# A change to a kernel

A Trainium2 kernel in raw Bass. Each change is traced through the code before it is run; then its result is given, and at the end why.

## The inputs

From the reference program:

~~~python
kernel_name = 'mk_cond_resid_d4_seqx_r2_3bbf1d'
~~~

The reference program's inputs, by name, type and shape:

~~~text
x: float32 [128, 128, 2048]
cond_128: float32 [128, 128]
fside_S_0: float32 [128]
L0_cond_weight: float32 [128, 32, 9]
L0_cond_c_weight: float32 [128, 128]
L1_cond_W0: float32 [128, 128]
L1_cond_b0: float32 [128]
L1_cond_W1: float32 [128, 128]
L1_cond_b1: float32 [128]
L1_cond_W2: float32 [128, 8]
L1_cond_b2: float32 [8]
L1_cond_weight: float32 [8, 128, 128, 1]
L1_cond_bias_k: float32 [8, 128]
L2_cond_weight: float32 [128, 32, 9]
L2_cond_c_weight: float32 [128, 128]
L3_cond_W0: float32 [128, 128]
L3_cond_b0: float32 [128]
L3_cond_W1: float32 [128, 128]
L3_cond_b1: float32 [128]
L3_cond_W2: float32 [128, 8]
L3_cond_b2: float32 [8]
L3_cond_weight: float32 [8, 128, 128, 1]
L3_cond_bias_k: float32 [8, 128]
~~~

## The kernel

This version passes the check below. Lines that stand in the diff are not repeated here, as marked.

~~~python
from contextlib import ExitStack
# ... lines 2 to 7 stand in the diff
P = 128
GROUPS = 4
CG = P // GROUPS
PH = 4
HALVES = 2
BANK = 512
PB = 2
CONV_BIAS, MIX1_BIAS, MIX3_BIAS, BIASES = (0, 1), 2, 6, 7
KIND_ORDER = (1, 2, 0, 3)
def conditioned_layers(nc, x, emb_t, eye, fside, conv_w, ctx_w, mlp, out):
    B, C, L = x.shape
    S = L // PH
    R = S // 2
    TAPS = conv_w[0].shape[0]
# ... lines 22 to 34 stand in the diff
        xph = [sb(f"xph{v}", [P, GROUPS, PB, S + 2]) for v in range(2)]
# ... lines 36 to 54 stand in the diff
            return room[v][:, used[v] - cols:used[v]]
        emb_sb = carve(0, B)
        eye_sb = carve(0, P)
# ... lines 58 to 76 stand in the diff
        max_ready = sem("max_ready")
        mlp_dve = sem("mlp_dve")
        bias_pe = sem("bias_pe")
        bias_ready = sem("bias_ready")
        agg_pe = sem("agg_pe")
        agg_act = sem("agg_act")
        agg_dve = sem("agg_dve")
# ... lines 84 to 91 stand in the diff
        half_ready = sem("half_ready")
        mid_ready = sem("mid_ready")
        y_ready = sem("y_ready")
        mix1_loaded = sem("mix1_loaded")
        mix3_loaded = sem("mix3_loaded")
        mix1_done = sem("mix1_done")
        xph1_ready = sem("xph1_ready")
        mix3_done = sem("mix3_done")
        out_ready = sem("out_ready")
        out_stored = [sem(f"out_stored{b}") for b in range(PB)]
        def stage0(i, j):
            return j if isinstance(i, int) and i == 0 else 8 * i - 4 + j
        def stage2(n, j):
            return 8 * n + 8 + j - (4 if isinstance(n, int) and n == PAIRS - 1 else 0)
        def pipeline(eng, step):
            step(0)
            step(1)
            with eng.Fori(2, PAIRS - 2) as i:
                step(i)
            step(PAIRS - 2)
            step(PAIRS - 1)
            step(PAIRS)
        def is_front(i):
            return not (isinstance(i, int) and i >= PAIRS)
        def is_back(i):
            return not (isinstance(i, int) and i < 1)
# ... lines 118 to 146 stand in the diff
                        sp.wait_ge(mix1_done, PB * GROUPS * n)
                    else:
                        sp.wait_ge(mix3_done, PB * n)
# ... lines 150 to 166 stand in the diff
                if has(i, 1):
                    load_mix(0, i + 1)
                if is_back(i):
                    for b in range(PB):
                        sp.wait_ge(out_ready, PB * (i - 1) + b + 1)
# ... lines 172 to 220 stand in the diff
            pe.wait_ge(filled, 1)
            for m in range(2):
                pe.matmul(psum[:, m, 0, 0:B], par[m]["w0"], emb_sb, start=True, stop=True).then_inc(mlp_pe, 1)
            for m in range(2):
                pe.wait_ge(mlp_act, 1 + m)
                pe.matmul(psum[:, m, 1, 0:B], par[m]["w1"], hid[m]["h"], start=True, stop=True).then_inc(mlp_pe, 1)
            for m in range(2):
                pe.wait_ge(mlp_act, 3 + m)
                pe.matmul(psum[:, m, 2, 0:EXPERTS], hid[m]["h1"], par[m]["w2"], start=True, stop=False)
                pe.matmul(psum[:, m, 2, 0:EXPERTS], ones[0:1, 0:B], par[m]["b2"][0:1, :], start=False,
                          stop=True).then_inc(mlp_pe, 1)
# ... lines 232 to 240 stand in the diff
                for g in range(GROUPS):
                    mm = pe.matmul(psum[CG * j:CG * (j + 1), 1, 2, B * g:B * (g + 1)],
                                   par[0]["bias_k"][0:EXPERTS, CG * g:CG * (g + 1)],
# ... lines 244 to 272 stand in the diff
            def mix1(i, b):
                for g in range(GROUPS):
                    for j in range(PH):
                        mm = pe.matmul(psum[CG * j:CG * (j + 1), b, g, :], mixw[0][:, b, CG * g:CG * (g + 1)],
                                       y[0][:, j, b, :], start=True, stop=True)
                    mm.then_inc(mix1_done, 1)
            def mix3(n, b):
                for j in range(PH):
                    mm = pe.matmul(psum[:, b, j, :], mixw[1][:, b, :], y[1][:, j, b, :], start=True, stop=True)
                mm.then_inc(mix3_done, 1)
            def step(i):
                first = isinstance(i, int) and i == 0
                second = isinstance(i, int) and i == 1
                def conv_free(stage):
# ... lines 287 to 292 stand in the diff
                if is_front(i):
                    for j in range(PH):
                        def free(pos, j=j):
# ... lines 296 to 304 stand in the diff
                        conv(0, j, free)
                if is_back(i):
                    for j in range(PH):
                        def free(pos, j=j):
                            if j == 0:
                                pe.wait_ge(dif2_ready, 4 * (i - 1) + pos + 1)
                            if j >= 2:
                                conv_free(stage2(i - 1, j))(pos)
                            elif is_front(i):
                                conv_free(stage2(i - 1, j))(pos)
                            elif pos == 0:
                                pe.wait_ge(out_ready, PB * (i - 2) + j + 1)
                        conv(1, j, free)
                if is_front(i):
                    pe.wait_ge(y_ready, stage0(i, PH - 1) + 1)
                    pe.wait_ge(mix1_loaded, 16 * PB * (i + 1))
                    for b in range(PB):
# ... lines 322 to 327 stand in the diff
                    for b in range(PB):
                        if is_front(i):
                            pe.wait_ge(xph1_ready, PB * GROUPS * i + GROUPS * (b + 1))
                        mix3(i - 1, b)
# ... lines 332 to 337 stand in the diff
                    act.wait_ge(mlp_pe, 2 * layer + m + 1)
                    nc.scalar.activation(hid[m][hout], psum[:, m, layer, 0:B], ACT.Gelu,
                                         bias=par[m][bias]).then_inc(mlp_act, 1)
            for m in range(2):
# ... lines 342 to 377 stand in the diff
                if not (isinstance(i, int) and i <= 1):
                    act.wait_ge(out_ready, PB * (i - 1))
                act.wait_ge(bias_ready, 4)
                for back in range(2):
                    if is_back(i) if back else is_front(i):
                        nc.scalar.copy(bias_now[:, back], bias_table[:, bass.ds(PB * (i - back), PB), :]
                                       ).then_inc(bias_picked, 1)
                act.wait_ge(bias_picked, 1 if isinstance(i, int) and i == 0 else
                            2 * i + (0 if isinstance(i, int) and i == PAIRS else 1))
            def step(i):
# ... lines 388 to 399 stand in the diff
                    for b in range(PB):
                        for g in range(GROUPS):
                            act.wait_ge(mix1_done, PB * GROUPS * i + GROUPS * b + g + 1)
# ... lines 403 to 408 stand in the diff
                        if not (isinstance(i, int) and i == 1):
                            act.wait_ge(out_stored[b], 16 * (i - 1))
                        nc.scalar.activation(outb[:, b, :].rearrange("p (s j) -> p j s", j=PH), psum[:, b, :, :],
                                             ACT.Identity, bias=bias_now[:, 1, b, MIX3_BIAS:MIX3_BIAS + 1]
                                             ).then_inc(out_ready, 1)
            pipeline(act, step)
        @block.vector
        def _(dve):
# ... lines 417 to 449 stand in the diff
                                        ALU.add).then_inc(bias_ready, 1)
            dve.wait_ge(bias_pe, 3)
            nc.vector.tensor_copy(bias_table[:, :, MIX3_BIAS], psum[:, 0, 2, 0:B]).then_inc(bias_ready, 1)
            dve.wait_ge(bias_pe, 4)
# ... lines 454 to 486 stand in the diff
                in0, in1, op = {0: (d[0], d[2], ALU.subtract), 1: (d[1], d[2], ALU.add),
                                2: (d[2], d[1], ALU.subtract), 3: (d[1], d[3], ALU.subtract)}[kind]
                nc.vector.tensor_tensor(dif[v][:, kind].rearrange("p g b r -> p (g b) r"), in0, in1,
# ... lines 490 to 540 stand in the diff
           L3_cond_b0, L3_cond_W1, L3_cond_b1, L3_cond_W2, L3_cond_b2, L3_cond_weight, L3_cond_bias_k):
    import numpy as np
    import concourse.bacc as bacc
    from concourse.bass_utils import run_bass_kernel_spmd
    nc = bacc.Bacc("TRN2", target_bir_lowering=False, num_devices=1)
    arrays = {}
    def give(name, a):
        a = np.ascontiguousarray(a)
        arrays[name] = a
        return nc.dram_tensor(name, a.shape, mybir.dt.from_np(a.dtype), kind="ExternalInput").ap()
    def taps(w):
        w = np.asarray(w)
        o, c, k = w.shape
        return w.reshape(o // c, c, c, k).transpose(3, 2, 0, 1)
    def experts(w):
        w = np.asarray(w)
        return w[..., 0].transpose(0, 2, 1).reshape(w.shape[0], -1)
    def col(a):
        return np.asarray(a).reshape(-1, 1)
    def row(a):
        return np.asarray(a).reshape(1, -1)
    x = np.asarray(x)
    args = {
        "x": give("x", x),
        "emb_t": give("emb_t", np.asarray(cond_128).T),
        "eye": give("eye", np.eye(x.shape[1], dtype=np.float32)),
        "fside": give("fside", col(fside_S_0)),
        "conv_w": [give("conv_w0", taps(L0_cond_weight)), give("conv_w2", taps(L2_cond_weight))],
        "ctx_w": [give("ctx_w0", np.asarray(L0_cond_c_weight).T), give("ctx_w2", np.asarray(L2_cond_c_weight).T)],
        "mlp": [
            {"w0": give("w0_1", L1_cond_W0), "b0": give("b0_1", col(L1_cond_b0)), "w1": give("w1_1", L1_cond_W1),
             "b1": give("b1_1", col(L1_cond_b1)), "w2": give("w2_1", L1_cond_W2), "b2": give("b2_1", row(L1_cond_b2)),
             "experts": give("experts_1", experts(L1_cond_weight)), "bias_k": give("bias_k_1", L1_cond_bias_k)},
            {"w0": give("w0_3", L3_cond_W0), "b0": give("b0_3", col(L3_cond_b0)), "w1": give("w1_3", L3_cond_W1),
             "b1": give("b1_3", col(L3_cond_b1)), "w2": give("w2_3", L3_cond_W2), "b2": give("b2_3", row(L3_cond_b2)),
             "experts": give("experts_3", experts(L3_cond_weight)), "bias_k": give("bias_k_3", L3_cond_bias_k)},
        ],
        "out": nc.dram_tensor("out", x.shape, F32, kind="ExternalOutput").ap(),
    }
    conditioned_layers(nc, **args)
    r = run_bass_kernel_spmd(nc, [arrays], core_ids=[0])
    return r.results[0]["out"]
~~~

## The check

Each version is built for the chip and then run in the instruction-level simulator with its race detector on. The run must end, and the outputs must be finite and agree with the reference within bounds. A version can fail by a data race, a semaphore race, a deadlock, NaN or inf, wrong values, a read of memory that it has not written, or a refusal by the build. The simulator fills memory that was never written with NaN and refuses most reads of bytes that still belong to an earlier tile. The race detector takes semaphore waits and drains, with what follows from them, as order. Queue order serves between TensorE's matmuls and transposes, except in the row-tile case below; on another engine it does not order a compute instruction's write after an earlier compute instruction's read, whatever the distance. It also counts as data races, when nothing orders them, two engines on one PSUM bank and 32-partition quadrant, reads included; two matmuls from different row tiles of one tiling mode into one bank and quadrant; and two Pool instructions in which different Q7 cores both read or both write the same 16 partitions, the cores being counted from each operand's start partition. A wait on an engine's compute instruction covers its earlier compute instructions. Most reads of SBUF or PSUM bytes last written under another tensor's name are refused, padding included.

## Change 1, to the kernel above

~~~diff
--- before.py
+++ after.py
@@ -2,6 +2,7 @@
 import concourse.bass as bass
 from concourse import mybir
 F32 = mybir.dt.float32
+BF16 = mybir.dt.bfloat16
 ALU = mybir.AluOpType
 ACT = mybir.ActivationFunctionType
 AX = mybir.AxisListType
@@ -22,13 +23,16 @@
     HALO = TAPS // 2
     PAIRS = B // PB
     EXPERTS = mlp[0]["w2"].shape[1]
+    PARTS = 3
+    ROWS = PARTS * PARTS * EXPERTS + 1
+    SPLIT = EXPERTS * P * P // P
     CHUNK = 4 * BANK
-    CHUNKS = 2 * P * P // CHUNK
+    CHUNKS = P * P // CHUNK
     assert C == P and B == P and S == BANK and PB * R == BANK and TAPS == 2 * PH + 1 and PAIRS > 4
     mix_dram = [nc.dram_tensor(f"mix_dram{m}", (B, P * P), F32).ap() for m in range(2)]
     with ExitStack() as ctx:
-        def sb(name, shape):
-            return ctx.enter_context(nc.sbuf_tensor(name, shape, F32))
+        def sb(name, shape, dtype=F32):
+            return ctx.enter_context(nc.sbuf_tensor(name, shape, dtype))
         def sem(name):
             return ctx.enter_context(nc.semaphore(name))
         xin = sb("xin", [P, PB, L])
@@ -36,19 +40,21 @@
         dif = [sb(f"dif{v}", [P, 4, GROUPS, PB, R]) for v in range(2)]
         y = [sb(f"y{v}", [P, PH, PB, S]) for v in range(2)]
         outb = sb("outb", [P, PB, L])
-        half = sb("half", [P, 2, 2, BANK])
+        half = sb("half", [P, 2, BANK])
         mid = sb("mid", [P, 2, 2, BANK])
-        wino = [sb(f"wino{v}", [P, 4, GROUPS, PH, CG]) for v in range(2)]
+        wino = [sb(f"wino{v}", [P, 4, PH, GROUPS, CG]) for v in range(2)]
         mixw = [sb(f"mixw{m}", [P, PB, P]) for m in range(2)]
         bias_table = sb("bias_table", [P, B, BIASES])
         bias_now = sb("bias_now", [P, 2, PB, BIASES])
         psum = ctx.enter_context(nc.psum_tensor("psum", [P, HALVES, 4, BANK], F32))
         blocks = [y[v][:].rearrange("p j b s -> p (j b s)")[:, 0:3 * BANK].rearrange(
-            "p (m g j o) -> p m g j o", m=3, g=GROUPS, j=PH) for v in range(2)]
+            "p (m j g o) -> p m j g o", m=3, g=GROUPS, j=PH) for v in range(2)]
         room = [y[v][:].rearrange("p j b s -> p (j b s)")[:, 3 * BANK:] for v in range(2)]
-        experts = [dif[v][:].rearrange("p k g b r -> p (k g b r)") for v in range(2)]
-        EXP_COLS = experts[0].shape[1]
-        stage_out = outb[:]
+        flat = xph[1][:].rearrange("p g b s -> p (g b s)")
+        part = [[flat[:, (2 * q + m) * SPLIT // 2:(2 * q + m + 1) * SPLIT // 2].bitcast(BF16) for m in range(2)]
+                for q in range(PARTS)]
+        rest = [mid[:, m, :, :].rearrange("p a n -> p (a n)") for m in range(2)]
+        rows = dif[1][:].rearrange("p k g b r -> p (k g b r)").bitcast(BF16)[0:ROWS, :]
         used = [0, 0]
         def carve(v, cols):
             used[v] += cols
@@ -58,19 +64,25 @@
         ones = carve(0, P)
         fside_sb = carve(0, 1)
         ctx_sb = [carve(0, P) for _ in range(2)]
+        eye16 = carve(0, P // 2).bitcast(BF16)
         par, hid = [], []
         for m in range(2):
             par.append({"w0": carve(1, P), "w1": carve(1, P), "w2": carve(1, EXPERTS), "b0": carve(1, 1),
                         "b1": carve(1, 1), "b2": carve(1, EXPERTS), "bias_k": carve(1, P)})
-            hid.append({"h": carve(0, P),
-                        "h1": carve(1, P), "logit": carve(0, EXPERTS), "nmax": carve(0, 1), "exp": carve(0, EXPERTS),
-                        "sum": carve(0, 1), "inv": carve(0, 1), "att": carve(0, EXPERTS), "att_t": carve(1, P)})
+            hid.append({"h": carve(0, P), "h1": carve(1, P), "nmax": carve(0, 1), "exp": carve(0, EXPERTS),
+                        "sum": carve(0, 1), "inv": carve(0, 1), "att": carve(0, EXPERTS), "att_t": carve(1, P),
+                        "part": [carve(0, EXPERTS // 2).bitcast(BF16) for _ in range(PARTS)],
+                        "rest": [carve(0, EXPERTS) for _ in range(PARTS - 1)], "rows": carve(0, ROWS),
+                        "rows_t": sb(f"att_rows_t{m}", [ROWS, P], BF16)})
         par_loaded = sem("par_loaded")
-        taps_loaded = sem("taps_loaded")
+        taps_loaded = [sem(f"taps_loaded{v}") for v in range(2)]
         taps_cleared = sem("taps_cleared")
-        experts_loaded = [sem(f"experts_loaded{v}") for v in range(2)]
-        wino_step = sem("wino_step")
-        wino_ready = sem("wino_ready")
+        experts_loaded = [sem(f"experts_loaded{m}") for m in range(2)]
+        parts_ready = sem("parts_ready")
+        rows_loaded = [sem(f"rows_loaded{m}") for m in range(2)]
+        wino_step = [sem(f"wino_step{v}") for v in range(2)]
+        wino_ready = [sem(f"wino_ready{v}") for v in range(2)]
+        dve_step = sem("dve_step")
         filled = sem("filled")
         mlp_pe = sem("mlp_pe")
         mlp_act = sem("mlp_act")
@@ -84,8 +96,7 @@
         agg_stored = [sem(f"agg_stored{v}") for v in range(2)]
         bias_picked = sem("bias_picked")
         x_loaded = sem("x_loaded")
-        phased_act = sem("phased_act")
-        phased_dve = sem("phased_dve")
+        phased = sem("phased")
         dif0_ready = sem("dif0_ready")
         dif2_ready = sem("dif2_ready")
         kind_done = sem("kind_done")
@@ -118,29 +129,39 @@
         def has(i, ahead):
             return not (isinstance(i, int) and i + ahead >= PAIRS)
         COPIES = [(p, g) for p in range(PH) for g in range(GROUPS)]
-        ACT_COPIES, DVE_COPIES = COPIES[:8], COPIES[8:]
+        LOTS = 2 * PH
         def phase_copy(p, g):
             dst = xph[0][CG * p:CG * (p + 1), g, :, 1:S + 1]
             src = xin[CG * g:CG * (g + 1), :, p:p + PH * (S - 1) + 1:PH]
             return dst, src
+        TAP_BLOCKS = [(p, j, m) for p in range(PH) for j in range(PH) for m in range(3)
+                      if 0 <= PH * (m - 1) + p - j + HALO < TAPS]
+        PAR_LOADS = 16 * (2 + 2 * 7 + 3)
+        ROW_LOADS = 16 * (PARTS * PARTS + 1)
         block = ctx.enter_context(nc.Block())
         @block.sync
         def _(sp):
+            for b in range(PB):
+                sp.dma_start(xin[:, b, :], x[b]).then_inc(x_loaded, 16)
             for v in range(2):
                 sp.wait_ge(taps_cleared, v + 1)
-                for p in range(PH):
-                    for j in range(PH):
-                        for m in range(3):
-                            k = PH * (m - 1) + p - j + HALO
-                            if 0 <= k < TAPS:
-                                sp.dma_start(blocks[v][CG * p:CG * (p + 1), m, :, j, :],
-                                             conv_w[v][k]).then_inc(taps_loaded, 16)
+                for p, j, m in TAP_BLOCKS:
+                    sp.dma_start(blocks[v][CG * p:CG * (p + 1), m, j, :, :],
+                                 conv_w[v][PH * (m - 1) + p - j + HALO]).then_inc(taps_loaded[v], 16)
             def load_x(n):
                 if not (isinstance(n, int) and n == 0):
-                    sp.wait_ge(phased_act, n)
-                    sp.wait_ge(phased_dve, n)
+                    sp.wait_ge(phased, n + 1)
                 for b in range(PB):
                     sp.dma_start(xin[:, b, :], x[PB * n + b]).then_inc(x_loaded, 16)
+            def store_agg(m):
+                for chunk in range(CHUNKS * m, CHUNKS * (m + 1)):
+                    sp.wait_ge(agg_act, chunk + 1)
+                    sp.wait_ge(agg_dve, chunk + 1)
+                    at = chunk * CHUNK - m * P * P
+                    sp.dma_start(mix_dram[m][:, at:at + CHUNK], outb[:, chunk % 2, :]
+                                 ).then_inc(agg_stored[chunk % 2], 16)
+                for v in range(2):
+                    sp.wait_ge(agg_stored[v], 16 * CHUNKS * (m + 1) // 2)
             def load_mix(m, n):
                 if not (isinstance(n, int) and n == 0):
                     if m == 0:
@@ -150,17 +171,9 @@
                 for b in range(PB):
                     src = mix_dram[m].rearrange("b (i o) -> b i o", i=P)
                     sp.dma_start(mixw[m][:, b, :], src[PB * n + b]).then_inc((mix1_loaded, mix3_loaded)[m], 16)
-            load_x(0)
-            for chunk in range(CHUNKS):
-                sp.wait_ge(agg_act, chunk + 1)
-                sp.wait_ge(agg_dve, chunk + 1)
-                m, at = divmod(chunk * CHUNK, P * P)
-                sp.dma_start(mix_dram[m][:, at:at + CHUNK], stage_out[:, chunk % 2, :]).then_inc(agg_stored[chunk % 2], 16)
             load_x(1)
-            for v in range(2):
-                sp.wait_ge(agg_stored[v], 16 * CHUNKS // 2)
+            store_agg(0)
             load_mix(0, 0)
-            load_mix(1, 0)
             def step(i):
                 if has(i, 2):
                     load_x(i + 2)
@@ -172,49 +185,49 @@
                         sp.dma_start(out[PB * (i - 1) + b], outb[:, b, :]).then_inc(out_stored[b], 16)
                     if has(i, 0):
                         load_mix(1, i)
+                else:
+                    store_agg(1)
+                    load_mix(1, 0)
             pipeline(sp, step)
             for b in range(PB):
                 sp.wait_ge(out_stored[b], 16 * PAIRS)
+        def weights_of(v, eng, done):
+            count = 0
+            def link(ins):
+                nonlocal count
+                count += 1
+                ins.then_inc(done, 1)
+                eng.wait_ge(done, count)
+            eng.wait_ge(par_loaded, PAR_LOADS)
+            eng.wait_ge(taps_loaded[v], 16 * len(TAP_BLOCKS))
+            before, here, after = (blocks[v][:, m].rearrange("p j g o -> p (j g o)") for m in range(3))
+            w = [wino[v][:, k].rearrange("p j g o -> p (j g o)") for k in range(4)]
+            for g in range(GROUPS):
+                link(eng.tensor_tensor(blocks[v][:, 1, :, g, :], blocks[v][:, 1, :, g, :],
+                                       eye_sb.rearrange("p (j o) -> p j o", j=PH), ALU.add))
+            link(eng.tensor_copy(w[0], before))
+            link(eng.tensor_copy(w[3], after))
+            link(eng.tensor_tensor(before, before, after, ALU.add))
+            link(eng.tensor_tensor(w[1], before, here, ALU.add))
+            link(eng.tensor_tensor(w[2], before, here, ALU.subtract))
+            link(eng.tensor_scalar(w[1], w[1], 0.5, None, ALU.mult))
+            eng.tensor_scalar(w[2], w[2], 0.5, None, ALU.mult).then_inc(wino_ready[v], 1)
         @block.gpsimd
         def _(pool):
-            pool.dma_start(emb_sb, emb_t).then_inc(par_loaded, 16)
-            pool.dma_start(eye_sb, eye).then_inc(par_loaded, 16)
-            for m in range(2):
-                for name in ("w0", "w1", "w2", "b0", "b1"):
-                    pool.dma_start(par[m][name], mlp[m][name]).then_inc(par_loaded, 16)
-                pool.dma_start(par[m]["b2"][0:1, :], mlp[m]["b2"]).then_inc(par_loaded, 16)
-                pool.dma_start(par[m]["bias_k"][0:EXPERTS, :], mlp[m]["bias_k"]).then_inc(par_loaded, 16)
-            pool.dma_start(fside_sb, fside).then_inc(par_loaded, 16)
-            for v in range(2):
-                pool.dma_start(ctx_sb[v], ctx_w[v]).then_inc(par_loaded, 16)
-            lot = 0
-            for m in range(2):
-                for at in range(0, P * P, EXP_COLS):
-                    v = lot % 2
-                    if lot >= 2:
-                        pool.wait_ge(agg_pe, (lot - 1) * EXP_COLS // CHUNK)
-                    pool.dma_start(experts[v][0:EXPERTS, :],
-                                   mlp[m]["experts"][:, at:at + EXP_COLS]).then_inc(experts_loaded[v], 16)
-                    pool.dma_start(experts[v][EXPERTS:EXPERTS + 1, :],
-                                   eye.rearrange("(a i) o -> a (i o)", a=1)[:, at:at + EXP_COLS]
-                                   ).then_inc(experts_loaded[v], 16)
-                    lot += 1
-            def middle(stage, j):
-                pool.wait_ge(half_ready, stage + 1)
-                if not (isinstance(stage, int) and stage < 2):
-                    pool.wait_ge(y_ready, stage - 1)
-                h1, h2 = half[:, j % 2, 0, :], half[:, j % 2, 1, :]
-                pool.tensor_tensor(mid[:, j % 2, 0, :], h1, h2, ALU.add).then_inc(mid_ready, 1)
-                pool.tensor_tensor(mid[:, j % 2, 1, :], h1, h2, ALU.subtract).then_inc(mid_ready, 1)
-            def step(i):
-                if is_front(i):
-                    for j in range(PH):
-                        middle(stage0(i, j), j)
-                if is_back(i):
-                    for j in range(PH):
-                        middle(stage2(i - 1, j), j)
-            pipeline(pool, step)
-        PAR_LOADS = 16 * (2 + 2 * 7 + 3)
+            for m in range(2):
+                pool.wait_ge(parts_ready, m + 1)
+                if m == 1:
+                    pool.wait_ge(agg_pe, CHUNKS)
+                for qa in range(PARTS):
+                    for qe in range(PARTS):
+                        at = (PARTS * qa + qe) * EXPERTS
+                        pool.dma_start(rows[at:at + EXPERTS, :].rearrange("k (q c) -> k q c", c=SPLIT),
+                                       part[qe][m].rearrange("(k q) c -> k q c", k=EXPERTS)
+                                       ).then_inc(rows_loaded[m], 16)
+                pool.dma_start(rows[ROWS - 1:ROWS, :].rearrange("a (i o) -> a i o", i=P),
+                               eye16.rearrange("(a i) o -> a i o", a=1)).then_inc(rows_loaded[m], 16)
+                if m == 0:
+                    weights_of(1, pool, wino_step[1])
         @block.tensor
         def _(pe):
             pe.wait_ge(par_loaded, PAR_LOADS)
@@ -232,9 +245,10 @@
             for m in range(2):
                 pe.wait_ge(mlp_dve, 1 + m)
                 pe.transpose(psum[0:EXPERTS, m, 3, 0:B], hid[m]["att"], eye_sb).then_inc(mlp_pe, 1)
+                pe.transpose(psum[0:ROWS, m, 3, B:2 * B], hid[m]["rows"], eye_sb).then_inc(mlp_pe, 1)
             for v in range(2):
                 pe.matmul(psum[:, v, 0, 0:B], ctx_sb[v], emb_sb, start=True, stop=True).then_inc(bias_pe, 1)
-            pe.wait_ge(mlp_dve, 4)
+            pe.wait_ge(mlp_dve, 6)
             pe.matmul(psum[:, 0, 2, 0:B], par[1]["bias_k"][0:EXPERTS, :], hid[1]["att_t"][0:EXPERTS, :],
                       start=True, stop=True).then_inc(bias_pe, 1)
             for j in range(PH):
@@ -244,29 +258,29 @@
                                    hid[0]["att_t"][0:EXPERTS, :], start=True, stop=True)
             mm.then_inc(bias_pe, 1)
             pe.wait_ge(bias_ready, 4)
-            chunk = 0
-            for m in range(2):
-                for at in range(0, P * P, EXP_COLS):
-                    lot = m * (P * P // EXP_COLS) + at // EXP_COLS
-                    pe.wait_ge(experts_loaded[lot % 2], 32 * (lot // 2 + 1))
-                    for c in range(0, EXP_COLS, CHUNK):
-                        if chunk >= 2:
-                            pe.wait_ge(agg_act, chunk - 1)
-                            pe.wait_ge(agg_dve, chunk - 1)
-                        for k in range(4):
-                            mm = pe.matmul(psum[:, chunk % 2, k, :], hid[m]["att_t"][0:EXPERTS + 1, :],
-                                           experts[lot % 2][0:EXPERTS + 1, c + k * BANK:c + (k + 1) * BANK],
-                                           start=True, stop=True)
-                        mm.then_inc(agg_pe, 1)
-                        chunk += 1
-            pe.wait_ge(agg_act, CHUNKS)
-            pe.wait_ge(agg_dve, CHUNKS)
-            pe.wait_ge(wino_ready, 2)
+            def aggregate(m, half_free):
+                pe.wait_ge(rows_loaded[m], ROW_LOADS)
+                for c in range(CHUNKS):
+                    chunk = m * CHUNKS + c
+                    if c < 2:
+                        half_free(c)
+                    else:
+                        pe.wait_ge(agg_act, chunk - 1)
+                        pe.wait_ge(agg_dve, chunk - 1)
+                    for k in range(4):
+                        at = c * CHUNK + k * BANK
+                        mm = pe.matmul(psum[:, c % 2, k, :], hid[m]["rows_t"][:], rows[:, at:at + BANK],
+                                       start=True, stop=True)
+                    mm.then_inc(agg_pe, 1)
+                pe.wait_ge(agg_act, (m + 1) * CHUNKS)
+                pe.wait_ge(agg_dve, (m + 1) * CHUNKS)
+            aggregate(0, lambda c: None)
+            pe.wait_ge(wino_ready[0], 1)
             def conv(v, j, free):
                 for pos, kind in enumerate(KIND_ORDER):
                     free(pos)
                     for g in range(GROUPS):
-                        mm = pe.matmul(psum[CG * g:CG * (g + 1), j % 2, kind, :], wino[v][:, kind, g, j, :],
+                        mm = pe.matmul(psum[CG * g:CG * (g + 1), j % 2, kind, :], wino[v][:, kind, j, g, :],
                                        dif[v][:, kind, g, :, :].rearrange("p b r -> p (b r)"),
                                        start=True, stop=True)
                     mm.then_inc(kind_done, 1)
@@ -287,6 +301,8 @@
                     def free(pos):
                         if pos == 0:
                             pe.wait_ge(half_ready, stage - 1)
+                        if pos == 1:
+                            pe.wait_ge(mid_ready, 2 * (stage - 1))
                         if pos == 2:
                             pe.wait_ge(y_ready, stage - 1)
                     return free
@@ -296,9 +312,7 @@
                             if j == 0:
                                 pe.wait_ge(dif0_ready, 4 * i + pos + 1)
                             if j < 2 and pos == 0 and not first:
-                                if second:
-                                    pe.wait_ge(xph1_ready, GROUPS * (j + 1))
-                                else:
+                                if not second:
                                     pe.wait_ge(out_ready, PB * (i - 2) + j + 1)
                             if j >= 2:
                                 conv_free(stage0(i, j))(pos)
@@ -322,6 +336,9 @@
                         if is_back(i):
                             pe.wait_ge(y_ready, stage2(i - 1, 2 + b) + 1)
                         mix1(i, b)
+                    if not is_back(i):
+                        aggregate(1, lambda c: pe.wait_ge(xph1_ready, GROUPS * (c + 1)))
+                        pe.wait_ge(wino_ready[1], 1)
                 if is_back(i):
                     pe.wait_ge(y_ready, stage2(i - 1, PH - 1) + 1)
                     pe.wait_ge(mix3_loaded, 16 * PB * i)
@@ -332,6 +349,19 @@
             pipeline(pe, step)
         @block.scalar
         def _(act):
+            for m in range(2):
+                act.dma_start(rest[m], mlp[m]["experts"].rearrange("k (q c) -> (k q) c", c=SPLIT)
+                              ).then_inc(experts_loaded[m], 16)
+                if m == 0:
+                    act.dma_start(emb_sb, emb_t).then_inc(par_loaded, 16)
+                    act.dma_start(eye_sb, eye).then_inc(par_loaded, 16)
+                for name in ("w0", "w1", "w2", "b0", "b1"):
+                    act.dma_start(par[m][name], mlp[m][name]).then_inc(par_loaded, 16)
+                act.dma_start(par[m]["b2"][0:1, :], mlp[m]["b2"]).then_inc(par_loaded, 16)
+                act.dma_start(par[m]["bias_k"][0:EXPERTS, :], mlp[m]["bias_k"]).then_inc(par_loaded, 16)
+            act.dma_start(fside_sb, fside).then_inc(par_loaded, 16)
+            for v in range(2):
+                act.dma_start(ctx_sb[v], ctx_w[v]).then_inc(par_loaded, 16)
             act.wait_ge(par_loaded, PAR_LOADS)
             for layer, (bias, hout) in enumerate((("b0", "h"), ("b1", "h1"))):
                 for m in range(2):
@@ -342,36 +372,35 @@
                 act.wait_ge(max_ready, 1 + m)
                 nc.scalar.activation(hid[m]["exp"], psum[:, m, 2, 0:EXPERTS], ACT.Exp, bias=hid[m]["nmax"],
                                      accum_out=hid[m]["sum"]).then_inc(mlp_act, 1)
-            for chunk in range(CHUNKS):
-                act.wait_ge(agg_pe, chunk + 1)
-                if chunk >= 2:
-                    act.wait_ge(agg_stored[chunk % 2], 16 * (chunk // 2))
-                nc.scalar.copy(stage_out[:, chunk % 2, 0:2 * BANK].rearrange("p (k n) -> p k n", k=2),
-                               psum[:, chunk % 2, 0:2, :]).then_inc(agg_act, 1)
-            def copy_lot(n, lot):
+            def stage_agg(m):
+                for chunk in range(CHUNKS * m, CHUNKS * (m + 1)):
+                    act.wait_ge(agg_pe, chunk + 1)
+                    if chunk >= 2:
+                        act.wait_ge(agg_stored[chunk % 2], 16 * (chunk // 2))
+                    nc.scalar.copy(outb[:, chunk % 2, 0:2 * BANK].rearrange("p (k n) -> p k n", k=2),
+                                   psum[:, chunk % 2, 0:2, :]).then_inc(agg_act, 1)
+            def copy_lot(n, lot, last=LOTS - 1):
                 if lot == 0:
                     act.wait_ge(x_loaded, 16 * PB * (n + 1))
                     if not (isinstance(n, int) and n == 0):
                         act.wait_ge(dif0_ready, 4 * n)
-                size = len(ACT_COPIES) // PH
-                for p, g in ACT_COPIES[lot * size:(lot + 1) * size]:
+                size = len(COPIES) // LOTS
+                for p, g in COPIES[lot * size:(lot + 1) * size]:
                     dst, src = phase_copy(p, g)
                     c = nc.scalar.copy(dst, src)
-                if lot == PH - 1:
-                    c.then_inc(phased_act, 1)
-            def halves(v, stage, j):
+                if lot == last:
+                    c.then_inc(phased, 1)
+            def half_of(v, stage, j):
                 act.wait_ge(kind_done, 4 * stage + 1)
                 if not (isinstance(stage, int) and stage < 2):
                     act.wait_ge(mid_ready, 2 * (stage - 1))
                 for b in range(PB):
-                    nc.scalar.activation(half[:, j % 2, 0, b * R:(b + 1) * R], psum[:, j % 2, 1, b * R:(b + 1) * R],
-                                         ACT.Identity, bias=bias_now[:, v, b, CONV_BIAS[v]:CONV_BIAS[v] + 1])
-                act.wait_ge(kind_done, 4 * stage + 2)
-                nc.scalar.copy(half[:, j % 2, 1, :], psum[:, j % 2, 2, :]).then_inc(half_ready, 1)
-            act.wait_ge(bias_ready, 4)
-            act.wait_ge(filled, 2)
+                    a = nc.scalar.activation(half[:, j % 2, b * R:(b + 1) * R], psum[:, j % 2, 1, b * R:(b + 1) * R],
+                                             ACT.Identity, bias=bias_now[:, v, b, CONV_BIAS[v]:CONV_BIAS[v] + 1])
+                a.then_inc(half_ready, 1)
             for lot in range(PH):
-                copy_lot(0, lot)
+                copy_lot(0, lot, PH - 1)
+            stage_agg(0)
             def pick_biases(i):
                 if is_back(i):
                     act.wait_ge(xph1_ready, PB * GROUPS * i)
@@ -388,12 +417,17 @@
                 pick_biases(i)
                 if is_front(i):
                     for j in range(PH):
-                        halves(0, stage0(i, j), j)
+                        half_of(0, stage0(i, j), j)
                         if has(i, 1):
                             copy_lot(i + 1, j)
                 if is_back(i):
                     for j in range(PH):
-                        halves(1, stage2(i - 1, j), j)
+                        half_of(1, stage2(i - 1, j), j)
+                        if has(i, 1):
+                            copy_lot(i + 1, PH + j)
+                else:
+                    for j in range(PH):
+                        copy_lot(1, PH + j)
                 if is_front(i):
                     if is_back(i):
                         act.wait_ge(dif2_ready, 4 * i)
@@ -403,6 +437,8 @@
                             nc.scalar.activation(xph[1][:, g, b, 1:S + 1], psum[:, b, g, :], ACT.Identity,
                                                  bias=bias_now[:, 0, b, MIX1_BIAS + g:MIX1_BIAS + g + 1]
                                                  ).then_inc(xph1_ready, 1)
+                    if not is_back(i):
+                        stage_agg(1)
                 if is_back(i):
                     for b in range(PB):
                         act.wait_ge(mix3_done, PB * (i - 1) + b + 1)
@@ -417,33 +453,52 @@
             chain = [0]
             def link(ins):
                 chain[0] += 1
-                ins.then_inc(wino_step, 1)
-                dve.wait_ge(wino_step, chain[0])
+                ins.then_inc(dve_step, 1)
+                dve.wait_ge(dve_step, chain[0])
             for v in range(2):
-                nc.vector.memset(blocks[v].rearrange("p m g j o -> p (m g j o)"), 0.0).then_inc(taps_cleared, 1)
-            nc.vector.memset(ones, 1.0)
-            for m in range(2):
-                last = nc.vector.memset(hid[m]["att_t"][0:EXPERTS + 1, :], 1.0)
-            last.then_inc(filled, 1)
-            for v in range(2):
+                nc.vector.memset(blocks[v].rearrange("p m j g o -> p (m j g o)"), 0.0).then_inc(taps_cleared, 1)
+            nc.vector.memset(ones, 1.0).then_inc(filled, 1)
+            def clear_edges(v):
                 edge = xph[v][:].rearrange("p g b s -> p (g b) s")
-                nc.vector.memset(edge[:, :, 0:1], 0.0)
-                last = nc.vector.memset(edge[:, :, S + 1:S + 2], 0.0)
-            last.then_inc(filled, 1)
-            dve.wait_ge(filled, 2)
+                link(nc.vector.memset(edge[:, :, 0:1], 0.0))
+                link(nc.vector.memset(edge[:, :, S + 1:S + 2], 0.0))
+            clear_edges(0)
+            for m in range(2):
+                link(nc.vector.memset(hid[m]["rows"], 1.0))
+            def split(m):
+                dve.wait_ge(experts_loaded[m], 16)
+                for q in range(PARTS - 1):
+                    link(nc.vector.tensor_copy(part[q][m], rest[m]))
+                    link(nc.vector.tensor_tensor(rest[m], rest[m], part[q][m], ALU.subtract))
+                nc.vector.tensor_copy(part[PARTS - 1][m], rest[m]).then_inc(parts_ready, 1)
+            dve.wait_ge(par_loaded, PAR_LOADS)
+            link(nc.vector.tensor_copy(eye16, eye_sb))
+            split(0)
             for m in range(2):
                 dve.wait_ge(mlp_pe, 5 + m)
                 nc.vector.tensor_reduce(hid[m]["nmax"], psum[:, m, 2, 0:EXPERTS], AX.X, ALU.max,
                                         negate=True).then_inc(max_ready, 1)
             for m in range(2):
+                h = hid[m]
                 dve.wait_ge(mlp_act, 5 + m)
-                link(nc.vector.reciprocal(hid[m]["inv"], hid[m]["sum"]))
-                nc.vector.tensor_scalar(hid[m]["att"], hid[m]["exp"], hid[m]["inv"], None,
-                                        ALU.mult).then_inc(mlp_dve, 1)
-            for m in range(2):
-                dve.wait_ge(mlp_pe, 7 + m)
+                link(nc.vector.reciprocal(h["inv"], h["sum"]))
+                link(nc.vector.tensor_scalar(h["att"], h["exp"], h["inv"], None, ALU.mult))
+                left = h["att"]
+                for q in range(PARTS):
+                    link(nc.vector.tensor_copy(h["part"][q], left))
+                    if q < PARTS - 1:
+                        link(nc.vector.tensor_tensor(h["rest"][q], left, h["part"][q], ALU.subtract))
+                        left = h["rest"][q]
+                for qa in range(PARTS):
+                    for qe in range(PARTS):
+                        at = (PARTS * qa + qe) * EXPERTS
+                        last = nc.vector.tensor_copy(h["rows"][:, at:at + EXPERTS], h["part"][qa])
+                last.then_inc(mlp_dve, 1)
+            for m in range(2):
+                dve.wait_ge(mlp_pe, 8 + 2 * m)
                 nc.vector.tensor_copy(hid[m]["att_t"][0:EXPERTS, :],
                                       psum[0:EXPERTS, m, 3, 0:B]).then_inc(mlp_dve, 1)
+                nc.vector.tensor_copy(hid[m]["rows_t"][:], psum[0:ROWS, m, 3, B:2 * B]).then_inc(mlp_dve, 1)
             for v in range(2):
                 dve.wait_ge(bias_pe, v + 1)
                 nc.vector.tensor_scalar(bias_table[:, :, CONV_BIAS[v]], psum[:, v, 0, 0:B], fside_sb, None,
@@ -454,33 +509,14 @@
             nc.vector.tensor_copy(
                 bias_table[:, :, MIX1_BIAS:MIX1_BIAS + GROUPS].rearrange("p b g -> p g b"),
                 psum[:, 1, 2, :].rearrange("p (g b) -> p g b", g=GROUPS)).then_inc(bias_ready, 1)
-            for chunk in range(CHUNKS):
-                dve.wait_ge(agg_pe, chunk + 1)
-                if chunk >= 2:
-                    dve.wait_ge(agg_stored[chunk % 2], 16 * (chunk // 2))
-                nc.vector.tensor_copy(stage_out[:, chunk % 2, 2 * BANK:4 * BANK].rearrange("p (k n) -> p k n", k=2),
-                                      psum[:, chunk % 2, 2:4, :]).then_inc(agg_dve, 1)
-            taps_each = sum(0 <= PH * (m - 1) + p - j + HALO < TAPS
-                            for p in range(PH) for j in range(PH) for m in range(3))
-            for v in range(2):
-                dve.wait_ge(taps_loaded, 16 * taps_each * 2)
-                before, here, after = (blocks[v][:, m].rearrange("p g j o -> p g (j o)") for m in range(3))
-                w = [wino[v][:, k].rearrange("p g j o -> p g (j o)") for k in range(4)]
-                for g in range(GROUPS):
-                    link(nc.vector.tensor_tensor(here[:, g], here[:, g], eye_sb, ALU.add))
-                link(nc.vector.tensor_copy(w[0], before))
-                link(nc.vector.tensor_copy(w[3], after))
-                link(nc.vector.tensor_tensor(before, before, after, ALU.add))
-                link(nc.vector.tensor_tensor(w[1], before, here, ALU.add))
-                link(nc.vector.tensor_tensor(w[2], before, here, ALU.subtract))
-                link(nc.vector.tensor_scalar(w[1], w[1], 0.5, None, ALU.mult))
-                nc.vector.tensor_scalar(w[2], w[2], 0.5, None, ALU.mult).then_inc(wino_ready, 1)
-            def copy_in(n):
-                dve.wait_ge(x_loaded, 16 * PB * (n + 1))
-                for p, g in DVE_COPIES:
-                    dst, src = phase_copy(p, g)
-                    c = nc.vector.tensor_copy(dst, src)
-                c.then_inc(phased_dve, 1)
+            def stage_agg(m):
+                for chunk in range(CHUNKS * m, CHUNKS * (m + 1)):
+                    dve.wait_ge(agg_pe, chunk + 1)
+                    if chunk >= 2:
+                        dve.wait_ge(agg_stored[chunk % 2], 16 * (chunk // 2))
+                    nc.vector.tensor_copy(outb[:, chunk % 2, 2 * BANK:4 * BANK].rearrange("p (k n) -> p k n", k=2),
+                                          psum[:, chunk % 2, 2:4, :]).then_inc(agg_dve, 1)
+            weights_of(0, dve, wino_step[0])
             def sums(v, kind, ready):
                 a = xph[v][:].rearrange("p g b s -> p (g b) s")
                 d = [a[:, :, q:q + 2 * R - 1:2] for q in range(4)]
@@ -490,51 +526,64 @@
                                         op).then_inc(ready, 1)
             def outputs(v, stage, j):
                 o = y[v][:, j]
+                h, u, w = half[:, j % 2, :], mid[:, j % 2, 0, :], mid[:, j % 2, 1, :]
+                k0, k2, k3 = (psum[:, j % 2, k, :] for k in (0, 2, 3))
+                dve.wait_ge(kind_done, 4 * stage + 2)
+                dve.wait_ge(half_ready, stage + 1)
+                if not (isinstance(stage, int) and stage < 2):
+                    dve.wait_ge(y_ready, stage - 1)
+                nc.vector.tensor_tensor(u, k2, h, ALU.add).then_inc(mid_ready, 1)
+                nc.vector.tensor_tensor(w, h, k2, ALU.subtract).then_inc(mid_ready, 1)
                 dve.wait_ge(kind_done, 4 * stage + 3)
                 dve.wait_ge(mid_ready, 2 * stage + 1)
-                nc.vector.tensor_tensor(o[:, :, 0:S:2], psum[:, j % 2, 0, :].rearrange("p (b r) -> p b r", b=PB),
-                                        mid[:, j % 2, 0, :].rearrange("p (b r) -> p b r", b=PB), ALU.add)
+                nc.vector.tensor_tensor(o[:, :, 0:S:2], k0.rearrange("p (b r) -> p b r", b=PB),
+                                        u.rearrange("p (b r) -> p b r", b=PB), ALU.add)
                 dve.wait_ge(kind_done, 4 * stage + 4)
                 dve.wait_ge(mid_ready, 2 * stage + 2)
-                nc.vector.tensor_tensor(o[:, :, 1:S:2], mid[:, j % 2, 1, :].rearrange("p (b r) -> p b r", b=PB),
-                                        psum[:, j % 2, 3, :].rearrange("p (b r) -> p b r", b=PB),
-                                        ALU.subtract).then_inc(y_ready, 1)
-            copy_in(0)
-            dve.wait_ge(phased_act, 1)
-            dve.wait_ge(phased_dve, 1)
-            dve.wait_ge(agg_pe, CHUNKS)
+                nc.vector.tensor_tensor(o[:, :, 1:S:2], w.rearrange("p (b r) -> p b r", b=PB),
+                                        k3.rearrange("p (b r) -> p b r", b=PB), ALU.subtract).then_inc(y_ready, 1)
+            dve.wait_ge(x_loaded, 16 * PB)
+            for p, g in COPIES[len(COPIES) // 2:]:
+                dst, src = phase_copy(p, g)
+                last = nc.vector.tensor_copy(dst, src)
+            last.then_inc(phased, 1)
+            stage_agg(0)
+            dve.wait_ge(phased, 2)
             for kind in KIND_ORDER:
                 sums(0, kind, dif0_ready)
-            dve.wait_ge(dif0_ready, 4)
-            copy_in(1)
+            split(1)
+            def first_sums2(n):
+                dve.wait_ge(xph1_ready, PB * GROUPS * (n + 1))
+                if not (isinstance(n, int) and n == 0):
+                    dve.wait_ge(kind_done, 4 * stage2(n - 1, PH - 1) + 4)
+                sums(1, KIND_ORDER[0], dif2_ready)
             def step(i):
                 if is_front(i):
                     for j in range(PH):
-                        if is_back(i):
-                            if j == 0:
-                                dve.wait_ge(xph1_ready, PB * GROUPS * i)
-                            sums(1, KIND_ORDER[j], dif2_ready)
                         if j == 0 and is_back(i):
                             dve.wait_ge(mix1_done, PB * GROUPS * i)
                         outputs(0, stage0(i, j), j)
+                        if is_back(i) and j < PH - 1:
+                            sums(1, KIND_ORDER[j + 1], dif2_ready)
                 else:
-                    dve.wait_ge(xph1_ready, PB * GROUPS * i)
-                    for kind in KIND_ORDER:
+                    for kind in KIND_ORDER[1:]:
                         sums(1, kind, dif2_ready)
-                for j in range(PH):
-                    if has(i, 1):
-                        if j == 0:
-                            dve.wait_ge(phased_act, i + 2)
-                            dve.wait_ge(phased_dve, i + 2)
-                            dve.wait_ge(kind_done, 4 * stage0(i, PH - 1) + 4)
-                        sums(0, KIND_ORDER[j], dif0_ready)
-                    if is_back(i):
+                if is_back(i):
+                    for j in range(PH):
                         if j == 0 and not (isinstance(i, int) and i == 1):
                             dve.wait_ge(mix3_done, PB * (i - 1))
                         outputs(1, stage2(i - 1, j), j)
-                if has(i, 2):
-                    dve.wait_ge(dif0_ready, 4 * (i + 2))
-                    copy_in(i + 2)
+                if has(i, 1):
+                    dve.wait_ge(phased, i + 3)
+                    dve.wait_ge(kind_done, 4 * stage0(i, PH - 1) + 4)
+                    for kind in KIND_ORDER:
+                        sums(0, kind, dif0_ready)
+                if is_front(i):
+                    if not is_back(i):
+                        stage_agg(1)
+                        dve.wait_ge(rows_loaded[1], ROW_LOADS)
+                        clear_edges(1)
+                    first_sums2(i)
             pipeline(dve, step)
 def kernel(x, cond_128, fside_S_0, L0_cond_weight, L0_cond_c_weight, L1_cond_W0, L1_cond_b0, L1_cond_W1, L1_cond_b1,
            L1_cond_W2, L1_cond_b2, L1_cond_weight, L1_cond_bias_k, L2_cond_weight, L2_cond_c_weight, L3_cond_W0,
~~~

### Trace

1. Hunks in the diff's order.
   - Setup: BF16, `PARTS`, `ROWS`, `SPLIT`, `CHUNKS = P*P//CHUNK` (now per matrix).
   - Buffers: `half` shrinks, `wino`/`blocks` are reordered. `part` lives in `xph[1]`, `rest` in `mid`, `rows` in `dif[1]`. `eye16`, `part`, `rest` and `rows` of `hid` are carved from `y[0]`; `att_rows_t{m}` is new.
   - Semaphores: per-v taps and wino, `parts_ready`, `rows_loaded`, `dve_step`, one `phased`.
   - SP: x first, then taps; `store_agg(0)` before the pipeline, `store_agg(1)` in step 0.
   - Pool: rows DMAs and `weights_of(1)`; `middle` is gone.
   - PE: an extra transpose per m, `aggregate(0)`, then `aggregate(1)` in step 0; a new `mid_ready` wait.
   - ACT: parameter DMAs, `half_of`, all later phase copies, split `stage_agg`.
   - DVE: splits, rows, `weights_of(0)`, the former Pool sums, reordered steps.

2. Sizes. `rest[m]` has 2*512 = 1024 columns and receives `SPLIT` = 128*EXPERTS columns, so EXPERTS = 8, ROWS = 73, CHUNK = 2048 and CHUNKS = 8. `part` covers 6*512 = 3072 of the 4112 columns of `xph[1]`. `rows` views 8192 fp32 columns as 16384 bf16 = P*P. Room v=0 uses 705 + 2*248 = 1201 of 2560 columns. SBUF shrinks by 4096 bytes for `half` and grows by 512 for `rows_t`. Space closes.

3. Counts on the new transposes. `mlp_pe` is 6 after the MLP, then 7 and 8 for m=0 and 9 and 10 for m=1. DVE waits `8 + 2 * m`, which fits. `mlp_dve` is 2 after the row copies, then +2 per m, so 6; PE waits 6. Banks (m,3) differ per m, so DVE reading one while PE writes the other does not collide. Row 72 of the transposed rows is the memset 1.0. Closed.

4. Do the waits close a cycle in the first trips? `phased` gets 1 from DVE and 1 from ACT for n=0, so `load_x(1)` passes at 2 and `sums(0)` at 2. In step 0 ACT does lots 0..7 of n=1, giving `phased` 3; SP `load_x(2)` and DVE both wait 3. SP then waits `mix1_done` 8 in `load_mix(0, 1)`, which PE gives before `aggregate(1)`. Pool's m=1 waits `agg_pe` 8, given by `aggregate(0)`. `aggregate(1)` waits `rows_loaded[1]` at 160, which Pool's ten DMAs give, and `xph1_ready` 4 and 8, given by ACT before `stage_agg(1)`. No cycle. `x_loaded` holds two DMAs per pair and is awaited at the full 32 per pair. Closed.

5. PSUM in the convolution: each (half, kind) is its own bank. ACT reads kind 1, DVE kinds 2, 0 and 3. Is reuse of kind 2 protected once DVE reads it for `u` and `w`? `pe.wait_ge(mid_ready, 2 * (stage - 1))` at pos 1 (kind 2) covers both reads of stage-2. `half_ready` covers kind 1 and `y_ready` covers kinds 0 and 3. `half` is rewritten after `act.wait_ge(mid_ready, 2 * (stage - 1))`. Closed. `mid[:, 1]` still holds `rest[1]` after `split(1)`, but the wait on `mid_ready` 1 in stage 0 covers DVE's earlier reads before stage 1 writes there.

6. Pool's `weights_of(1)`: operands are SBUF fp32, every step but the last is linked, and the Q7 cores keep their own partitions. Its outputs are awaited by `pe.wait_ge(wino_ready[1], 1)` at the end of PE's step 0. It also reads `eye_sb`, which was carved from `y[0]`. Position: 1536 + 128 = 1664 to 1792, in j=1, b=1 of `y[0]` (1536 to 2048). Who overwrites it? DVE's `outputs(0, 1, 1)` in step 0 writes `y[0][:, 1]`. What orders that write after Pool's read? DVE waits `kind_done`, `half_ready` and `mid_ready`. Behind `kind_done`, PE waited `wino_ready[0]`, `rows_loaded[0]`, `agg_act`, `agg_dve` and `dif0_ready`. `rows_loaded[0]` comes from DMAs issued before `weights_of(1)`; `wino_ready[1]` is awaited only after mix1. ACT and SP wait on nothing of Pool's `weights_of`. So nothing orders the pair.

7. `eye16` in the same room: 1536 + 641 = 2177 to 2241, inside j=2, b=0. Pool's m=1 DMA reads it, after `parts_ready` 2, `agg_pe` 8 and the whole of `weights_of(1)`. DVE's `outputs(0, 2, 2)` writes those columns. The only consumers of `rows_loaded[1]` are PE's `aggregate(1)`, which follows mix1 and so `pe.wait_ge(y_ready, stage0(i, PH - 1) + 1)`, and DVE after `stage_agg(1)`. Both follow all four `y[0]` writes. This read against that write is also unordered.

8. `part[qe][1]` lies in `xph[1]`, and Pool's m=1 DMAs read it. ACT in step 0 writes `xph[1][:, g, b, 1:S + 1]` after `act.wait_ge(mix1_done, ...)`. `mix1_done` depends on `y_ready` 4 and on `mix1_loaded`, which hangs on `store_agg(0)`; neither involves `rows_loaded[1]`. DVE's `clear_edges(1)` does wait for `rows_loaded[1]`, but ACT's write does not. A third unordered pair.

9. Could the DMAs be ordered by circumstance? The Trainium skill says that only the full completion semaphore tells that a DMA is done. No chain from `rows_loaded[1]` reaches ACT's writes to `xph[1][:, g, b, 1:S + 1]` or DVE's `outputs` writes to `y[0]` in step 0.

10. Source patterns: `part[qe][m].rearrange("(k q) c -> k q c", k=EXPERTS)` and `eye16.rearrange("(a i) o -> a i o", a=1)` step partitions in a non-leading dim of an SBUF side. The Trainium skill's DMA rules warn that such a pattern builds and runs but mis-addresses on the chip. How the simulator reads it is not shown. If it follows the chip, the aggregates would be wrong or the read out of bounds; if it reads flat, the data are right. This is a second possible fault, not decided by the printed lines.

11. `rows` in `dif[1]`: the m=1 DMAs overwrite after `agg_pe` 8. `sums(1, ...)` first writes `dif[1]` after `stage_agg(1)`, so after all `agg_pe`. Closed.

12. Weighing: steps 6, 7 and 8 give unordered pairs on every schedule, because no semaphore joins Pool's late reads of `y[0]` and `xph[1]` to those step 0 writes by DVE and ACT. Step 10 is possible but depends on unseen modelling. The forecast is a data race, most likely on `y[0]` or `xph[1]`.

Verdict before the run: it fails with a data race (chance of passing: 5 in 100).

### Result

The version was refused by the build.

~~~text
AssertionError: Cannot rearrange SBTensorHandle or PSumTensorHandle across different partitions
  line 629, in kernel: conditioned_layers(nc, **args)
  line 215, in conditioned_layers: @block.gpsimd
  line 225, in _: part[qe][m].rearrange("(k q) c -> k q c", k=EXPERTS)
~~~

## Trying a fix

Step 10 named the pattern: the message's `part[qe][m].rearrange("(k q) c -> k q c", k=EXPERTS)`, line 225, is its first source; `eye16` follows with the same slip. DRAM copies can regroup rows legally. Steps 6 to 8's unordered pairs, hidden by the refusal, also need waits.

~~~diff
--- before.py
+++ after.py
@@ -31,4 +31,7 @@
     assert C == P and B == P and S == BANK and PB * R == BANK and TAPS == 2 * PH + 1 and PAIRS > 4
     mix_dram = [nc.dram_tensor(f"mix_dram{m}", (B, P * P), F32).ap() for m in range(2)]
+    part_dram = [[nc.dram_tensor(f"part_dram{q}_{m}", (EXPERTS, P * P), BF16).ap() for m in range(2)]
+                 for q in range(PARTS)]
+    eye16_dram = nc.dram_tensor("eye16_dram", (P, P), BF16).ap()
     with ExitStack() as ctx:
         def sb(name, shape, dtype=F32):
@@ -80,4 +83,5 @@
         experts_loaded = [sem(f"experts_loaded{m}") for m in range(2)]
         parts_ready = sem("parts_ready")
+        parts_stored = sem("parts_stored")
         rows_loaded = [sem(f"rows_loaded{m}") for m in range(2)]
         wino_step = [sem(f"wino_step{v}") for v in range(2)]
@@ -217,4 +221,10 @@
             for m in range(2):
                 pool.wait_ge(parts_ready, m + 1)
+                for q in range(PARTS):
+                    pool.dma_start(part_dram[q][m].rearrange("k (q c) -> (k q) c", c=SPLIT),
+                                   part[q][m]).then_inc(parts_stored, 16)
+                if m == 0:
+                    pool.dma_start(eye16_dram, eye16).then_inc(parts_stored, 16)
+                pool.wait_ge(parts_stored, 16 * (PARTS * (m + 1) + 1))
                 if m == 1:
                     pool.wait_ge(agg_pe, CHUNKS)
@@ -222,9 +232,7 @@
                     for qe in range(PARTS):
                         at = (PARTS * qa + qe) * EXPERTS
-                        pool.dma_start(rows[at:at + EXPERTS, :].rearrange("k (q c) -> k q c", c=SPLIT),
-                                       part[qe][m].rearrange("(k q) c -> k q c", k=EXPERTS)
-                                       ).then_inc(rows_loaded[m], 16)
-                pool.dma_start(rows[ROWS - 1:ROWS, :].rearrange("a (i o) -> a i o", i=P),
-                               eye16.rearrange("(a i) o -> a i o", a=1)).then_inc(rows_loaded[m], 16)
+                        pool.dma_start(rows[at:at + EXPERTS, :], part_dram[qe][m]).then_inc(rows_loaded[m], 16)
+                pool.dma_start(rows[ROWS - 1:ROWS, :],
+                               eye16_dram.rearrange("(a i) o -> a (i o)", a=1)).then_inc(rows_loaded[m], 16)
                 if m == 0:
                     weights_of(1, pool, wino_step[1])
@@ -432,4 +440,6 @@
                     if is_back(i):
                         act.wait_ge(dif2_ready, 4 * i)
+                    else:
+                        act.wait_ge(parts_stored, 16 * (2 * PARTS + 1))
                     for b in range(PB):
                         for g in range(GROUPS):
@@ -553,4 +563,5 @@
                 sums(0, kind, dif0_ready)
             split(1)
+            dve.wait_ge(wino_ready[1], 1)
             def first_sums2(n):
                 dve.wait_ge(xph1_ready, PB * GROUPS * (n + 1))
~~~

Every SBUF side now keeps its partitions in dim 0. `parts_stored` reaches 64, then 112, and `rows_loaded` still reaches 160 per matrix. DVE's wait on `wino_ready[1]` orders Pool's `eye_sb` reads, and ACT's wait on 112 orders the reads of `part`; neither is behind what it holds back. The risk is that tensor, scalar and vector code was never reached by the build, so a hidden refusal or race may remain. Chance of passing: 66 in 100.

The patched version passed the check.

The run confirms that the build accepts the patch and that the check passes, in the simulator and not on a chip. The patch cures the refusal. No run tested the two added waits alone, nor whether the `eye16` pattern would have been refused. Pool's direct copies now go through DRAM, and DVE starts step 0 only after Pool's `weights_of(1)`; a wait on `wino_step[1]` at `GROUPS` would cover the `eye_sb` reads earlier.

## Why change 1 failed

The rule is the message's own: an SBUF or PSUM tensor cannot be rearranged "across different partitions". The Trainium skill's SBUF page agrees that a compute operand's partitions come from dim 0 alone; its DMA page says that a pattern whose non-leading dim steps partitions builds and runs but mis-addresses, so page and build differ. Before the change, Pool's loads sliced `mlp[m]["experts"]` and regrouped `eye` in DRAM, where partitions do not come in.

On a chip. The build refuses this version, so no program exists and nothing reaches a chip.

The trace in hindsight. Step 10 quoted the right line but let it go: it took over the statement that such a pattern "builds and runs" and asked only how the simulator would read it. That the builder itself might object was not weighed, although a refusal comes before any race.

Step 12 then ranked the races first, and its forecast of a data race was false: the build stopped before the simulator could look for one. The pairs of steps 6, 7 and 8 follow from the printed waits but were not run. In the patched version DVE waits for `wino_ready[1]` before its first `outputs`, `eye16` is read only by the store that precedes the m=0 loads, and ACT waits for `parts_stored` at 112 before its first `xph[1]` writes.

To carry over. When a change adds a `rearrange` of an SBUF or PSUM tensor, for a DMA or for a compute instruction, check it for a split of dim 0: this builder refuses one such as `"(k q) c -> k q c"` before any ordering question arises. Regrouping on the DRAM side, with a wait on the store, passed here.
